# Planning phase: two-slot pipeline for the per-group block totals and bases, with PSUM evacuations and casts moved to ScalarE

A Trainium2 kernel in raw Bass, reviewed for correctness before it was run.

## The reference

~~~python
import numpy as np
import jax
import jax.numpy as jnp
def _softmax(x, axis=-1):
    return jax.nn.softmax(x, axis=axis)
def _gelu(x):
    return jax.nn.gelu(x, approximate=True)
def _silu(x):
    return jax.nn.silu(x)
def _sigmoid(x):
    return jax.nn.sigmoid(x)
def _layernorm(x, axis=-1, eps=1e-05):
    m = jnp.mean(x, axis=axis, keepdims=True)
    v = jnp.var(x, axis=axis, keepdims=True)
    return (x - m) / jnp.sqrt(v + eps)
def _scatter_add(tgt, idx, src, axis=0):
    return tgt.at[idx].add(src)
def _segment_sum(src, seg, n):
    return jax.ops.segment_sum(src, seg, n)
kernel_name = 'mk_gnn_resnorm_d1_gnn_r8_3e2c7a'
def setup_inputs(seed: int=0):
    np.random.seed(seed)
    _w = jnp.asarray
    def _rec_inputs():
        import jax
        import jax.numpy as jnp
        _gk = jax.random.key(seed)
        x = -0.000202 + 1 * jax.random.normal(jax.random.fold_in(_gk, 1), (12500, 128), jnp.float32)
        _s = jax.random.randint(jax.random.fold_in(_gk, 2), (200000,), 0, 12500, jnp.int32)
        _d = jax.random.randint(jax.random.fold_in(_gk, 3), (200000,), 0, 12500, jnp.int32)
        _loop = jnp.arange(12500, dtype=jnp.int32)
        src = jnp.concatenate([_s, _d, _loop])
        dst = jnp.concatenate([_d, _s, _loop])
        _o = jnp.argsort(dst, stable=True)
        src = src[_o]
        dst = dst[_o]
        return (x, src, dst)
    x, src, dst = _rec_inputs()
    def _L0_gnn_setup():
        import jax, jax.numpy as jnp
        import numpy as np
        N_NODES = 6250
        N_EDGES = 100000
        DIM = 128
        ATTN_DIM = 64
        key = jax.random.key(seed)
        ks = jax.random.split(key, 8)
        X = jax.random.normal(ks[0], (N_NODES, DIM), dtype=jnp.float32)
        edge_index = jax.random.randint(ks[1], (2, N_EDGES), 0, N_NODES, dtype=jnp.int64)
        s = 1.0 / np.sqrt(DIM)
        sa = 1.0 / np.sqrt(ATTN_DIM)
        Wq = jax.random.uniform(ks[2], (DIM, ATTN_DIM), jnp.float32, -s, s)
        Wk = jax.random.uniform(ks[3], (DIM, ATTN_DIM), jnp.float32, -s, s)
        Wphi = jax.random.uniform(ks[4], (ATTN_DIM,), jnp.float32, -sa, sa)
        Wy_w = jax.random.uniform(ks[5], (DIM, DIM), jnp.float32, -s, s)
        Wy_b = jax.random.uniform(ks[6], (DIM,), jnp.float32, -s, s)
        We = jax.random.uniform(ks[7], (ATTN_DIM, DIM), jnp.float32, -sa, sa)
        return {'X': X, 'edge_index': edge_index, 'Wq': Wq, 'Wk': Wk, 'Wphi': Wphi, 'Wy_w': Wy_w, 'Wy_b': Wy_b, 'We': We}
    _L0_gnn_all = _L0_gnn_setup()
    _L0_gnn_in = {k: v for k, v in _L0_gnn_all.items() if k in ('Wq', 'Wk', 'Wphi', 'Wy_w', 'Wy_b', 'We')}
    del _L0_gnn_all
    return {'x': x, 'src': src, 'dst': dst, 'L0_gnn_Wq': _L0_gnn_in['Wq'], 'L0_gnn_Wk': _L0_gnn_in['Wk'], 'L0_gnn_Wphi': _L0_gnn_in['Wphi'], 'L0_gnn_Wy_w': _L0_gnn_in['Wy_w'], 'L0_gnn_Wy_b': _L0_gnn_in['Wy_b'], 'L0_gnn_We': _L0_gnn_in['We']}
def reference(x, src, dst, L0_gnn_Wq, L0_gnn_Wk, L0_gnn_Wphi, L0_gnn_Wy_w, L0_gnn_Wy_b, L0_gnn_We):
    import jax
    import jax.numpy as jnp
    def _L0_gnn_ref(X, edge_index, Wq, Wk, Wphi, Wy_w, Wy_b, We):
        import jax, jax.numpy as jnp
        import numpy as np
        N_NODES = 6250
        N_EDGES = 100000
        DIM = 128
        ATTN_DIM = 64
        N = X.shape[0]
        src, dst = (edge_index[0], edge_index[1])
        q = (X @ Wq)[src]
        k = (X @ Wk)[dst]
        e = jnp.tanh(q + k)
        scores = e @ Wphi
        scores = scores - jnp.max(scores)
        exp_scores = jnp.exp(scores)
        denom = jax.ops.segment_sum(exp_scores, src, num_segments=N)
        alpha = exp_scores / (denom[src] + 1e-09)
        vy = (X @ Wy_w + Wy_b)[dst]
        ve = e @ We
        msg = alpha[:, None] * (vy + ve)
        out = jax.ops.segment_sum(msg, src, num_segments=N)
        return out
    edge_index = jnp.stack([src, dst])
    x = _layernorm(x + _L0_gnn_ref(x, edge_index, L0_gnn_Wq, L0_gnn_Wk, L0_gnn_Wphi, L0_gnn_Wy_w, L0_gnn_Wy_b, L0_gnn_We), axis=-1)
    return x
_drawn_inputs = setup_inputs
def setup_inputs(seed=0):
    import zlib
    import numpy as np
    out = dict(_drawn_inputs(seed))
    spreads = {}
    factors = {}
    for name, (base, spread) in spreads.items():
        noise = np.random.default_rng([zlib.crc32(name.encode()), seed]).standard_normal(out[name].shape)
        drawn = base * np.exp(spread * noise) if base else spread * noise
        out[name] = jnp.asarray(drawn.astype(out[name].dtype))
    for name, factor in factors.items():
        out[name] = (out[name] * factor).astype(out[name].dtype)
    return out
~~~

## The kernel before

This version passed the check below.

Parts that the change does not touch are left out, as marked.

~~~python
import concourse.bass as bass
from concourse import mybir
from contextlib import ExitStack
PARTS = 128
COLS = 64
UNIT = 4
PAIR = 2
UNITS_PER_PAIR = PAIR * PARTS // UNIT
UNITS_PER_ROW = COLS // UNIT
UNITS_PER_TILE = PARTS // UNIT
CHUNK = 16
PAIRS_PER_CHUNK = CHUNK // PAIR
LOOSE_BOUND = 30.0
FAR = 65536.0
SKIP = float(1 << 21)
class Counter:
    def __init__(self, sem):
        self.sem, self.value = sem, 0
    def add(self, by):
        self.value += by
        return (self, self.value)
class Queue:
# ... lines 23 to 40 left out
def gnn_program(nc, x, src, dst, Wq, Wk, Wphi, Wy_w, Wy_b, We, out):
    f32, i32, u32 = mybir.dt.float32, mybir.dt.int32, mybir.dt.uint32
    bf16, f16 = mybir.dt.bfloat16, mybir.dt.float16
    ALU, ACT, AX = mybir.AluOpType, mybir.ActivationFunctionType, mybir.AxisListType
    N, D = x.shape
    E = src.shape[0]
    A = Wq.shape[1]
    NB = -(-N // PARTS)
    LAST = N - (NB - 1) * PARTS
    NT = -(-E // PARTS)
    EW = E // PARTS
    EREST = E - EW * PARTS
    ROW = A + D
    SUMS = D + A + 1
    SLOT = ROW + A + 1
    TPG = min(NT, PARTS * COLS // PARTS, (PARTS * COLS - NB * (UNIT - 1)) // PARTS)
    NG = -(-NT // TPG)
# ... lines 58 to 60 left out
    NP = -(-max_pairs // PAIRS_PER_CHUNK) * PAIRS_PER_CHUNK
    NTS = NP * PAIR
    LU = NTS * UNITS_PER_TILE
    MAPC = 16
    assert NP <= PARTS * MAPC and N + 1 < 1 << 14 and NB * (UNIT - 1) < PARTS * COLS // 2
    NBL = 8
    NBH = -(-NB // NBL)
    assert TPG * NBL <= 512
    PB = 512 // NB
    GB = 4
    table = nc.dram_tensor("table", (N + 1, ROW), f32).ap()
    slist = nc.dram_tensor("sorted_list", (LU, UNIT), i32).ap()
    ctx = ExitStack()
    with ctx:
        def scope():
            return ExitStack()
        def sb(where, name, shape, dt):
            return where.enter_context(nc.sbuf_tensor(name, shape, dt))
        def sem(name):
            return Counter(ctx.enter_context(nc.semaphore(name)))
        bank = [ctx.enter_context(nc.psum_tensor(f"bank{i}", [PARTS, 512], f32)) for i in range(8)]
# ... lines 82 to 101 left out
        Q = {k: Queue() for k in ("sync", "gpsimd", "vector", "scalar", "tensor")}
        SP, PO, VE, AC, PE = (Q[k] for k in ("sync", "gpsimd", "vector", "scalar", "tensor"))
        po, ve, ac, pe = sem("pool_done"), sem("vector_done"), sem("scalar_done"), sem("tensor_done")
        fence_sems = {k: sem(f"fence_{k}") for k in Q}
        def V(build, *waits):
            return VE.put(build, [(ve, ve.value), *waits] if ve.value else waits, ve)
        def fence():
            for k, q in Q.items():
# ... lines 110 to 135 left out
        ZU = max(z for z in range(1, 65) if LU // PARTS % z == 0)
# ... lines 137 to 139 left out
        MANY = 1 << 20
        pads = None
        if EREST:
            VE.put(lambda e: e.memset(srcs[:, EW:NT], MANY), (), ve)
            pads = VE.put(lambda e: e.memset(dsts[:, EW:NT], 0), (), ve)
        for t_, a_ in ((srcs, src), (dsts, dst)):
            SP.put(lambda e, t_=t_, a_=a_: e.dma_start(t_[:, 0:EW], a_[0:EW * PARTS].rearrange("(p c) -> p c", p=PARTS)), (), el, 16)
# ... lines 147 to 153 left out
        tabx = sem("table_x_written")
        PO.put(lambda e: e.iota(row1[:, :], [[1, PARTS]], base=1, channel_multiplier=0,
                                allow_small_or_imprecise_dtypes=True), (), po)
        PO.put(lambda e: e.iota(part[:, :], [[0, 1]], base=1, channel_multiplier=1,
                                allow_small_or_imprecise_dtypes=True), (), po)
        iotas = PO.put(lambda e: e.iota(row1c[:, :, :], [[1, PARTS], [0, CHUNK]], base=1, channel_multiplier=0,
                                        allow_small_or_imprecise_dtypes=True), (), po)
        V(lambda e: e.tensor_scalar(identf[:, :], row1[:, :], part[:, :], None, ALU.is_equal), iotas)
        V(lambda e: e.tensor_scalar(identb[:, :], row1[:, :], part[:, :], None, ALU.is_equal))
        V(lambda e: e.tensor_scalar(before[:, :], row1[:, :], part[:, :], None, ALU.is_gt))
        V(lambda e: e.scalar_tensor_tensor(before_far[:, :], identf[:, :], FAR, before[:, :], ALU.mult, ALU.add))
        V(lambda e: e.memset(ones[:, :], 1.0))
        V(lambda e: e.memset(onesf[:, :], 1.0))
        V(lambda e: e.tensor_reduce(BOUND, phi[:, :], AX.X, ALU.add, apply_absolute_value=True), loaded)
        V(lambda e: e.tensor_scalar(NSHIFT, BOUND, -1.0, None, ALU.mult))
        V(lambda e: e.tensor_scalar(passes[:, :], BOUND[0:1, :], LOOSE_BOUND, 1.0, ALU.is_ge, ALU.add))
        consts = (ve, ve.value)
        V(lambda e: e.memset(row0[:, :], 0.0))
        V(lambda e: e.tensor_scalar(row0[:, 0:A], phi[0:1, :], 0.0, 60.0, ALU.is_lt, ALU.mult))
        row0_made = V(lambda e: e.tensor_scalar(row0[:, 0:A], row0[:, 0:A], -30.0, None, ALU.add))
        tab0 = sem("table_row_0_written")
        SP.put(lambda e: e.dma_start(table[0:1, :], row0[:, :]), (row0_made,), tab0, 16)
# ... lines 176 to 179 left out
        def zero_list():
            AC.put(lambda e: e.dma_start(slist.rearrange("(p r a) u -> p r (a u)", p=PARTS, a=ZU), spread(zeros[:, :], LU // PARTS // ZU, ZU * UNIT)),
                   (zeroed,), lz, 16)
        TX = 4
        def table_x(i):
            r0, r1 = N * i // TX, N * (i + 1) // TX
            if r1 > r0:
                AC.put(lambda e: e.dma_start(table[1 + r0:1 + r1, A:ROW], x[r0:r1, :]), (), tabx, 16)
        PO.put(lambda e: e.iota(rowt[:, :, :], [[1, max(NBH, NBL)], [0, TPG]], base=0, channel_multiplier=0,
                                allow_small_or_imprecise_dtypes=True), (), po)
        rows = PO.put(lambda e: e.iota(rowbc[:, :, :], [[1, NB], [0, CHUNK]], base=0, channel_multiplier=0,
                                       allow_small_or_imprecise_dtypes=True), (), po)
        S_ = srcs[:, :]
        D_ = dsts[:, :]
        tmp = sortd[:, :, :].rearrange("p g e -> p (g e)")[:, 0:NT]
        a = V(lambda e: e.tensor_scalar(tmp, S_, 7, None, ALU.logical_shift_right), (el, el.value))
        blk_made = AC.put(lambda e: e.activation(blk[:, :], tmp, ACT.Copy), (a,), ac)
        high = rec_lo[:, :].bitcast(i32)
        a = VE.put(lambda e: e.tensor_scalar(high, tmp, NBL.bit_length() - 1, None, ALU.logical_shift_right), (a,), ve)
        hi_made = AC.put(lambda e: e.activation(blk_hi[:, :], high, ACT.Copy), (a,), ac)
        V(lambda e: e.tensor_scalar(tmp, tmp, NBL - 1, None, ALU.bitwise_and), blk_made)
        lo_made = V(lambda e: e.tensor_copy(blk_lo[:, :], tmp))
        parts_made = (hi_made, lo_made)
        V(lambda e: e.tensor_scalar(S_, S_, PARTS - 1, None, ALU.bitwise_and))
        a = AC.put(lambda e: e.activation(D_, D_, ACT.Copy, scale=256.0, bias=257.0), some((el, el.value), pads), ac)
        V(lambda e: e.tensor_tensor(D_, D_, S_, ALU.add), a)
        a = V(lambda e: e.tensor_scalar(tmp, D_, 11, None, ALU.logical_shift_right))
        AC.put(lambda e: e.activation(rec_hi[:, :], tmp, ACT.Copy), (a,), ac)
        a = V(lambda e: e.tensor_scalar(D_, D_, 2047, None, ALU.bitwise_and))
        AC.put(lambda e: e.activation(rec_lo[:, :], D_, ACT.Copy), (a, hi_made), ac)
        V(lambda e: e.memset(starts[:, :, 0:1], 0.0))
        COUNT, TURNED = [bank[4], bank[5]], [bank[6], bank[7]]
        c_ = {}
        short = V(lambda e: e.memset(counts[:, NG - 1, :], 0.0)) if g_tiles[-1] < TPG else None
        def count_onehots(g):
            k, T, a = g % 3, g_tiles[g], g * TPG
            for hot_, number, n in ((hoth, blk_hi, NBH), (hotl, blk_lo, NBL)):
                c_["hot", g] = VE.put(lambda e, h=hot_, b=number, n=n: e.tensor_tensor(
                    h[:, k, :, 0:T], spread(b[:, a:a + T], n, T), rowt[:, 0:n, 0:T], ALU.is_equal),
                    some(c_.get(("count", g - 3)), rows, *parts_made), ve)
        def count_tiles(g):
            k, T, C = g % 3, g_tiles[g], COUNT[g % 2]
            for t in range(T):
                c_["count", g] = PE.put(lambda e, t=t: e.matmul(C[0:NBH, t * NBL:(t + 1) * NBL], hoth[:, k, :, t], hotl[:, k, :, t], start=True, stop=True),
                                        some(c_["hot", g], c_.get(("tiles", g - 2))), pe)
            c_["tiles", g] = AC.put(lambda e: e.activation(tiles_of[:, g % 2, 0:T * NBL], C[0:NBH, 0:T * NBL], ACT.Copy),
                                    some(c_["count", g], c_.get(("turned", g - 2))), ac)
        def count_turn(g):
            T, C = g_tiles[g], TURNED[g % 2]
            tv = tiles_of[:, g % 2, 0:T * NBL].rearrange("h (t l) -> h l t", l=NBL)
            for l in range(NBL):
                c_["turned", g] = PE.put(lambda e, l=l: e.matmul(C[0:T, l * NBH:(l + 1) * NBH], tv[:, l, :], identb[0:NBH, 0:NBH], start=True, stop=True),
                                         some(c_["tiles", g], c_.get(("counts", g - 2)), consts), pe)
            c_["counts", g] = AC.put(lambda e: e.activation(counts[0:T, g, :].rearrange("t (h l) -> t h l", l=NBL),
                                                            C[0:T, 0:NBL * NBH].rearrange("t (l h) -> t h l", h=NBH), ACT.Copy),
                                     some(c_["turned", g], short), ac)
        xl = [sem(f"x_loaded_{i}") for i in range(2)]
        ks = [sem(f"k_stored_{i}") for i in range(2)]
        q3v = q3[:, :].rearrange("p (b s f) -> p b s f", s=3, f=A)
        NQ = -(-NB // GB)
        n_ = {}
        def q_split(i):
            b0 = i * GB
            n = min(GB, NB - b0)
            return i % 2, b0, n, n if b0 + n < NB or LAST == PARTS else n - 1
        def node_load(i):
            s, b0, n, whole = q_split(i)
            waits = some(n_.get(("turn", i - 2)))
            if whole < n:
                waits = [VE.put(lambda e: e.memset(xin[:, s, whole, :], 0.0), waits, ve)]
            if whole:
                n_["load", i] = SP.put(lambda e: e.dma_start(
# ... lines 252 to 255 left out
        def node_turn(i):
            s, b0, n, whole = q_split(i)
            X = bank[s]
            for j in range(n):
                n_["turn", i] = PE.put(lambda e, j=j: e.transpose(X[:, j * PARTS:(j + 1) * PARTS], xin[:, s, j, :], identf[:, :]),
                                       some(n_["load", i], n_.get(("xT", i - 2)), consts), pe)
            n_["xT", i] = AC.put(lambda e: e.activation(xT[:, s, 0:n * PARTS], X[:, 0:n * PARTS], ACT.Copy),
                                 some(n_["turn", i], n_.get(("kq", i - 2))), ac)
        def node_product(i):
            s, b0, n, whole = q_split(i)
            B_ = bank[2 + s]
            for j in range(n):
                n_["kq", i] = PE.put(lambda e, j=j: e.matmul(B_[:, j * 2 * A:(j + 1) * 2 * A], xT[:, s, j * PARTS:(j + 1) * PARTS],
                                                             wkq[:, :], start=True, stop=True),
                                     some(n_["xT", i], n_.get(("kq_out", i - 2)), loaded), pe)
            kq = B_[:, 0:n * 2 * A].rearrange("p (b c) -> p b c", c=2 * A)
            n_["kq_out", i] = AC.put(lambda e: e.activation(kst[:, s, 0:n, :], kq, ACT.Copy),
                                     some(n_["kq", i], n_.get(("k_stored", i - 2)), n_.get(("q", i - 2))), ac)
            for w0, w, r in [(0, whole, PARTS)] * (whole > 0) + [(whole, 1, LAST)] * (whole < n):
                r0 = 1 + (b0 + w0) * PARTS
                n_["k_stored", i] = AC.put(lambda e, w0=w0, w=w, r=r, r0=r0: e.dma_start(
                    table[r0:r0 + (w - 1) * PARTS + r, 0:A].rearrange("(b p) f -> p b f", p=r),
                    kst[0:r, s, w0:w0 + w, 0:A]), (n_["kq_out", i],), ks[s], 16)
        def node_q0(i):
            s, b0, n, whole = q_split(i)
            n_["q0", i] = AC.put(lambda e: e.activation(q3v[:, b0:b0 + n, 0, :], kst[:, s, 0:n, A:2 * A], ACT.Copy), (n_["kq_out", i],), ac)
        def node_q1(i):
            s, b0, n, whole = q_split(i)
            n_["q", i] = VE.put(lambda e: e.tensor_tensor(rest[:, s, 0:n, :], kst[:, s, 0:n, A:2 * A], q3v[:, b0:b0 + n, 0, :], ALU.subtract),
                                some(n_["q0", i], n_.get(("q2", i - 2))), ve)
            n_["q1", i] = AC.put(lambda e: e.activation(q3v[:, b0:b0 + n, 1, :], rest[:, s, 0:n, :], ACT.Copy), (n_["q", i],), ac)
        def node_q2(i):
            s, b0, n, whole = q_split(i)
            n_["q2", i] = VE.put(lambda e: e.tensor_tensor(q3v[:, b0:b0 + n, 2, :], rest[:, s, 0:n, :], q3v[:, b0:b0 + n, 1, :], ALU.subtract),
                                 (n_["q1", i],), ve)
        N_STAGES = [(node_load, 0), (node_turn, 1), (node_product, 2), (node_q0, 2), (node_q1, 3), (node_q2, 4)]
        GPS = -(-NG // (NQ + 4))
        C_STAGES = [(count_onehots, 0), (count_turn, 2), (count_tiles, 1)]
        STEPS = max(-(-(NG + 2) // GPS), NQ + 4)
        for i in range(STEPS):
            for stage, lag in N_STAGES:
                if 0 <= i - lag < NQ:
                    stage(i - lag)
            for g in range(i * GPS, (i + 1) * GPS):
                for stage, lag in C_STAGES:
                    if 0 <= g - lag < NG:
                        stage(g - lag)
            if 1 <= i <= TX:
                table_x(i - 1)
            if i == 0:
                zero_list()
        for i in range(STEPS, TX + 1):
            table_x(i - 1)
        SP.put(None, [(c, c.value) for c in (*xl, *ks)])
        AC.put(None, [(lz, 16)])
        fence()
        early.close()
        NE = NB + 1
        UPG = PARTS * UNITS_PER_ROW
        plan = scope()
        basei = sb(plan, "base_int", [PARTS, 3, PB, NB], i32)
        toti = basei[:, 0, :, :]
        unit_row = sb(plan, "unit_number_row", [PARTS, UPG], f16)
        unit_no = sb(plan, "unit_number", [PARTS, UNITS_PER_ROW], f32)
        ge = sb(plan, "unit_at_or_past_start", [PARTS, 2, UPG], f16)
        map_ge = sb(plan, "pair_past_block", [PARTS, MAPC, NB], bf16)
        stepi = sb(plan, "steps_int", [PARTS, 3, NG], i32)
        steph = sb(plan, "step_parts", [PARTS, NG, 2], f16)
        destf = sb(plan, "unit_destinations_f32", [PARTS, NG * UNITS_PER_ROW], f32)
        pair_no = sb(plan, "pair_number", [PARTS, MAPC], f32)
        bmf = sb(plan, "pair_block", [PARTS, MAPC], f32)
        minus = sb(plan, "minus_the_one_before", [PARTS, PARTS], f32)
        rowp = sb(plan, "row_block_pairs", [PARTS, 3, NB], f32)
        colf = sb(plan, "col_starts_units", [PARTS, 6, NG], f32)
        colp = sb(plan, "col_block_pairs", [PARTS, 4], f32)
        colpi = sb(plan, "col_block_pairs_int", [PARTS, 1], i32)
        colph = sb(plan, "col_block_pairs_f16", [PARTS, 1], f16)
        PO.put(lambda e: e.iota(unit_row[:, :], [[1, UPG]], base=0, channel_multiplier=0,
                                allow_small_or_imprecise_dtypes=True), (), po)
        PO.put(lambda e: e.iota(unit_no[:, :], [[1, UNITS_PER_ROW]], base=0, channel_multiplier=UNITS_PER_ROW,
                                allow_small_or_imprecise_dtypes=True), (), po)
        UNIT_BITS, UPP_BITS = UNIT.bit_length() - 1, UNITS_PER_PAIR.bit_length() - 1
        nos = PO.put(lambda e: e.iota(pair_no[:, :], [[1, MAPC]], base=0, channel_multiplier=MAPC,
                                      allow_small_or_imprecise_dtypes=True), (), po)
        assert UNIT == 1 << UNIT_BITS and UNITS_PER_PAIR == 1 << UPP_BITS
        TOT, BASE = bank[6], bank[7]
        tot_free = base_free = counted = (ac, ac.value)
        for g0 in range(0, NG, PB):
            m = min(PB, NG - g0)
            flat_c = counts[0:TPG, g0:g0 + m, 0:NB]
            v3 = lambda ap, m=m: ap[:, 0:m * NB].rearrange("p (g b) -> p g b", b=NB)
            a = PE.put(lambda e, f=flat_c, m=m: e.matmul(TOT[:, 0:m * NB], ones[0:TPG, :], f, start=True, stop=True), some(counted, tot_free), pe)
            b = PE.put(lambda e, f=flat_c, m=m: e.matmul(BASE[0:TPG, 0:m * NB], before[0:TPG, 0:TPG], f, start=True, stop=True), some(base_free), pe)
            tot_free = V(lambda e, m=m, v3=v3: e.tensor_scalar(toti[:, 0:m, :], v3(TOT[:, :]), float(UNIT - 1), None, ALU.add), a)
            V(lambda e, m=m: e.tensor_scalar(toti[:, 0:m, :], toti[:, 0:m, :], UNIT_BITS, None, ALU.logical_shift_right))
            V(lambda e, m=m, g0=g0: e.tensor_copy(units[:, g0:g0 + m, :], toti[:, 0:m, :]))
            unit_made = ve.value
            for g in range(g0, g0 + m):
                VE.put(lambda e, g=g: e.tensor_tensor_scan(starts[:, g, 1:NE], units[:, g, :], units[:, g, :], 0.0, ALU.add, ALU.bypass),
                       [(ve, unit_made)], ve)
            base_free = V(lambda e, m=m, g0=g0, v3=v3: e.scalar_tensor_tensor(
                basei[0:TPG, 0, 0:m, :], starts[0:TPG, g0:g0 + m, 0:NB], float(UNIT), v3(BASE[0:TPG, :]), ALU.mult, ALU.add), b)
            V(lambda e, m=m: e.tensor_scalar(basei[0:TPG, 1, 0:m, :], basei[0:TPG, 0, 0:m, :], -PARTS, None, ALU.bitwise_and))
            V(lambda e, m=m: e.tensor_scalar(basei[0:TPG, 2, 0:m, :], basei[0:TPG, 0, 0:m, :], PARTS - 1, None, ALU.bitwise_and))
            V(lambda e, m=m, g0=g0: e.tensor_copy(base[0:TPG, :, g0:g0 + m, :], basei[0:TPG, 1:3, 0:m, :]))
        COLB = bank[4]
        for g in range(NG):
            PE.put(lambda e, g=g: e.matmul(COLB[0:NE, g:g + 1], starts[0:1, g, :], ones[0:1, 0:1], start=True, stop=True), [(ve, ve.value)], pe)
            a = PE.put(lambda e, g=g: e.matmul(COLB[0:NB, NG + g:NG + g + 1], units[0:1, g, :], ones[0:1, 0:1], start=True, stop=True), (), pe)
        cstart, cunit, cupto, cdelta, cstep = (colf[:, i, :] for i in range(5))
        V(lambda e: e.tensor_copy(cstart[0:NE], COLB[0:NE, 0:NG]), a)
        V(lambda e: e.tensor_copy(cunit[0:NB], COLB[0:NB, NG:2 * NG]))
        V(lambda e: e.tensor_tensor_scan(cupto[0:NB], cunit[0:NB], cunit[0:NB], 0.0, ALU.add, ALU.bypass))
        V(lambda e: e.tensor_scalar(colpi[0:NB, :], cupto[0:NB, NG - 1:NG], float(UNITS_PER_PAIR - 1), None, ALU.add))
        V(lambda e: e.tensor_scalar(colpi[0:NB, :], colpi[0:NB, :], UPP_BITS, None, ALU.logical_shift_right))
        a = V(lambda e: e.tensor_copy(colph[0:NB, :], colpi[0:NB, :]))
        a = PE.put(lambda e: e.matmul(BASE[0:NB, 0:1], before[0:NB, 0:NB], colph[0:NB, :], start=True, stop=True), (a, base_free), pe)
        V(lambda e: e.tensor_scalar(colp[0:NB, 0:1], BASE[0:NB, 0:1], float(UNITS_PER_PAIR), None, ALU.mult), a)
        V(lambda e: e.tensor_tensor(cdelta[0:NB], cupto[0:NB], cunit[0:NB], ALU.subtract))
        V(lambda e: e.tensor_tensor(cdelta[0:NB], cdelta[0:NB], cstart[0:NB], ALU.subtract))
        V(lambda e: e.tensor_scalar(cdelta[0:NB], cdelta[0:NB], colp[0:NB, 0:1], None, ALU.add))
        V(lambda e: e.tensor_scalar(minus[:, :], row1[:, :], -1.0, part[:, :], ALU.add, ALU.is_equal))
        a = V(lambda e: e.tensor_tensor(minus[:, :], identf[:, :], minus[:, :], ALU.subtract))
        a = PE.put(lambda e: e.matmul(TOT[0:NE, 0:NG], minus[0:NB, 0:NE], cdelta[0:NB], start=True, stop=True), (a, tot_free), pe)
        V(lambda e: e.tensor_scalar(colp[:, 1:2], part[:, :], float(NE), SKIP, ALU.is_equal, ALU.mult))
        V(lambda e: e.tensor_scalar(cstep[0:NE], TOT[0:NE, 0:NG], colp[0:NE, 1:2], None, ALU.add), a)
        V(lambda e: e.tensor_copy(stepi[0:NE, 0, :], cstep[0:NE]))
        V(lambda e: e.tensor_scalar(stepi[0:NE, 1, :], stepi[0:NE, 0, :], 2047, None, ALU.bitwise_and))
        V(lambda e: e.tensor_scalar(stepi[0:NE, 2, :], stepi[0:NE, 0, :], 11, None, ALU.arith_shift_right))
        V(lambda e: e.tensor_copy(steph[0:NE, :, :].rearrange("p g s -> p s g"), stepi[0:NE, 1:3, :]))
        step_made = ve.value
        GH = 512 // (2 * UNITS_PER_ROW)
        DEST = bank[0:4]
        assert NG <= 4 * GH and UPG <= 2048
        ge_free = [None] * 2
        for g in range(NG):
            k = g % 2
            a = VE.put(lambda e, g=g, k=k: e.tensor_scalar(ge[0:NE, k, :], unit_row[0:NE, :], cstart[0:NE, g:g + 1], None, ALU.is_ge),
                       some(ge_free[k], nos, (ve, step_made)), ve)
            gv = ge[0:NE, k, :].rearrange("b (p j) -> b p j", j=UNITS_PER_ROW)
            for j in range(UNITS_PER_ROW):
                o = 2 * (g % GH * UNITS_PER_ROW + j)
                ge_free[k] = PE.put(lambda e, g=g, j=j, o=o, gv=gv: e.matmul(
                    DEST[g // GH][:, o:o + 2], gv[:, :, j], steph[0:NE, g, :], start=True, stop=True), (a,), pe)
        for h in range(-(-NG // GH)):
            m = min(GH, NG - h * GH)
            dv = DEST[h][:, 0:m * UNITS_PER_ROW * 2].rearrange("p (g j s) -> p g j s", g=m, s=2)
            df = destf[:, h * GH * UNITS_PER_ROW:(h * GH + m) * UNITS_PER_ROW].rearrange("p (g j) -> p g j", g=m)
            di = dest[:, h * GH * UNITS_PER_ROW:(h * GH + m) * UNITS_PER_ROW].rearrange("p (g j) -> p g j", g=m)
            V(lambda e, dv=dv, df=df, m=m: e.scalar_tensor_tensor(df, dv[:, :, :, 1], 2048.0, spread(unit_no[:, :], m, UNITS_PER_ROW), ALU.mult, ALU.add),
              *some(*ge_free))
            V(lambda e, dv=dv, df=df, di=di: e.tensor_tensor(di, df, dv[:, :, :, 0], ALU.add))
        tot, pairs, pend = (rowp[:, i, :] for i in range(3))
        toti2 = toti[:, 0, :]
        V(lambda e: e.tensor_reduce(tot, units[:, :, :].rearrange("p g b -> p b g"), AX.X, ALU.add))
        V(lambda e: e.tensor_scalar(toti2, tot, float(UNITS_PER_PAIR - 1), None, ALU.add))
        V(lambda e: e.tensor_scalar(toti2, toti2, UPP_BITS, None, ALU.logical_shift_right))
        V(lambda e: e.tensor_copy(pairs, toti2))
        V(lambda e: e.tensor_tensor_scan(pend, pairs, pairs, 0.0, ALU.add, ALU.bypass))
        V(lambda e: e.tensor_copy(used[:, :], pend[0:1, NB - 1:NB]))
        V(lambda e: e.tensor_tensor(map_ge[:, :, :], pair_no[:, :].rearrange("p (j a) -> p j a", a=1).to_broadcast([PARTS, MAPC, NB]),
                                    spread(pend, MAPC, NB), ALU.is_ge), nos)
        V(lambda e: e.tensor_reduce(bmf[:, :], map_ge[:, :, :], AX.X, ALU.add))
        V(lambda e: e.tensor_scalar(bmf[:, :], bmf[:, :], float(NB - 1), None, ALU.min))
        V(lambda e: e.tensor_scalar(bmap[:, 0, :], bmf[:, :], float(3 * A), None, ALU.mult))
        V(lambda e: e.tensor_scalar(bmap[:, 1, :], bmf[:, :], float(SUMS), None, ALU.mult))
        fence()
        plan.close()
        late = scope()
        NHC = -(-TPG // CHUNK)
        hot = sb(late, "block_onehots", [PARTS, 2, NHC, NB, CHUNK], bf16)
        hotr = sb(late, "row_onehots", [PARTS, 2, PARTS, CHUNK], bf16)
        hotc = sb(late, "col_onehots", [PARTS, 2, COLS, CHUNK], bf16)
        recc = sb(late, "col_records", [PARTS, 2, 2, COLS, CHUNK], f16)
        pos = sb(late, "places", [PARTS, 2, TPG], f32)
        posi = sb(late, "places_int", [PARTS, TPG], i32)
        prc = sb(late, "place_row_col_int", [PARTS, 2, TPG], i32)
        prow = sb(late, "place_row", [PARTS, 2, TPG], bf16)
        pcol = sb(late, "place_col", [PARTS, 2, TPG], bf16)
        shi = sb(late, "record_high_out", [PARTS, COLS], f32)
        relu = sb(late, "relu_out", [PARTS, 4, NB], bf16)
        near = sb(late, "one_minus_far", [PARTS, 1], f32)
        bias_of = sb(late, "place_bias", [PARTS, TPG], f32)
        def scalar_has(g, c, t0):
            return t0 == c * CHUNK and c < NHC - 1
        V(lambda e: e.memset(bias_of[:, :], -FAR))
        for c in range(NHC - 1):
            V(lambda e, t0=c * CHUNK: e.memset(bias_of[:, t0:t0 + min(PB, CHUNK)], -1.0))
        near_made = V(lambda e: e.memset(near[:, :], 1.0 - FAR))
        relu_n, relu_done, summed = [0], [None] * 4, {}
        hot_made, hot_free = {}, {}
        def make_hot(g, c):
            m = min(CHUNK, g_tiles[g] - c * CHUNK)
            a = g * TPG + c * CHUNK
            hot_made[g, c] = VE.put(lambda e: e.tensor_tensor(
                hot[:, g % 2, c, :, 0:m], spread(blk[:, a:a + m], NB, m), rowbc[:, :, 0:m], ALU.is_equal),
                some(hot_free.get((g - 2, c))), ve)
        PL = {VE: [bank[0], bank[1], bank[2], bank[7]], AC: [bank[3], bank[4]]}
        pl_free = {VE: [None] * 4, AC: [None] * 2}
        pl_n = {VE: 0, AC: 0}
        split_done, prow_free = {}, {}
        def place(g, c):
            T = min(g_tiles[g], (c + 1) * CHUNK)
            for t0 in range(c * CHUNK, T, PB):
                m = min(PB, T - t0)
                E_ = AC if scalar_has(g, c, t0) else VE
                k = pl_n[E_] % len(PL[E_])
                pl_n[E_] += 1
                P = PL[E_][k]
                for t in range(t0, t0 + m):
                    o = P[:, (t - t0) * NB:(t - t0 + 1) * NB]
                    sel = identb[0:TPG, t:t + 1].to_broadcast([TPG, PARTS])
                    PE.put(lambda e, o=o, sel=sel: e.matmul(o, sel, base[0:TPG, 0, g, :], start=True, stop=False),
                           some(pl_free[E_][k]), pe)
                    PE.put(lambda e, o=o, sel=sel: e.matmul(o, sel, base[0:TPG, 1, g, :], start=False, stop=False), (), pe)
                    placed = PE.put(lambda e, o=o, t=t: e.matmul(o, before_far[:, :], hot[:, g % 2, c, :, t - c * CHUNK], start=False, stop=True),
                                    (hot_made[g, c],), pe)
                if E_ is AC:
                    for t in range(t0, t0 + m):
                        w = relu_n[0] % len(relu_done)
                        relu_n[0] += 1
                        pl_free[AC][k] = relu_done[w] = AC.put(lambda e, P=P, t=t, t0=t0, w=w: e.activation(
                            relu[:, w, :], P[:, (t - t0) * NB:(t - t0 + 1) * NB], ACT.Relu, bias=near[:, :], accum_out=pos[:, g % 2, t:t + 1]),
                            some(placed, split_done.get(g - 2), relu_done[w], near_made), ac)
                    summed[g] = pl_free[AC][k]
                    continue
                pl_free[VE][k] = VE.put(lambda e, P=P, t0=t0, m=m: e.tensor_reduce(
                    pos[:, g % 2, t0:t0 + m], P[:, 0:m * NB].rearrange("p (t b) -> p t b", b=NB), AX.X, ALU.max),
                    some(placed, split_done.get(g - 2)), ve)
            hot_free[g, c] = placed
        def split_places(g):
            T = g_tiles[g]
            V(lambda e: e.tensor_tensor(posi[:, 0:T], pos[:, g % 2, 0:T], bias_of[:, 0:T], ALU.add), *some(summed.get(g)))
            V(lambda e: e.tensor_scalar(prc[:, 0, 0:T], posi[:, 0:T], COLS.bit_length() - 1, None, ALU.arith_shift_right))
            V(lambda e: e.tensor_scalar(prc[:, 1, 0:T], posi[:, 0:T], COLS - 1, None, ALU.bitwise_and))
            V(lambda e: e.tensor_scalar(prow[:, g % 2, 0:T], prc[:, 0, 0:T], 1.0, None, ALU.add))
            split_done[g] = V(lambda e: e.tensor_scalar(pcol[:, g % 2, 0:T], prc[:, 1, 0:T], 1.0, None, ALU.add))
        OUTP = [bank[5], bank[6]]
        outp_free = [None] * 2
# ... lines 495 to 497 left out
        def make_records(g, c):
            m = min(CHUNK, g_tiles[g] - c * CHUNK)
            a = g * TPG + c * CHUNK
            cols = slice(c * CHUNK, c * CHUNK + m)
            k = n_chunk[0] % 2
            n_chunk[0] += 1
            b = VE.put(lambda e: e.tensor_tensor(hotc[:, k, :, 0:m], spread(pcol[:, g % 2, cols], COLS, m), row1c[:, 0:COLS, 0:m], ALU.is_equal),
                       some(rec_free[k], split_done[g]), ve)
            VE.put(lambda e: e.tensor_tensor(hotr[:, k, :, 0:m], spread(prow[:, g % 2, cols], PARTS, m), row1c[:, :, 0:m], ALU.is_equal), (), ve)
            hi = VE.put(lambda e: e.tensor_tensor(recc[:, k, 0, :, 0:m], hotc[:, k, :, 0:m], spread(rec_hi[:, a:a + m], COLS, m), ALU.mult), (b,), ve)
            for t in range(m):
                rec_made[g, c] = AC.put(lambda e, t=t: e.activation(recc[:, k, 1, :, t], hotc[:, k, :, t], ACT.Copy, scale=rec_lo[:, a + t:a + t + 1]),
                             some(b, rec_free[k]), ac)
            rec_made[g, c] = (rec_made[g, c], hi, k)
        def add_records(g, c):
            T = g_tiles[g]
            O = OUTP[g % 2]
            lo_, hi, k = rec_made[g, c]
            for t in range(min(CHUNK, T - c * CHUNK)):
                last = PE.put(lambda e, t=t: e.matmul(O[:, 0:2 * COLS], hotr[:, k, :, t], recc[:, k, :, :, t],
                                                      start=c + t == 0, stop=c * CHUNK + t == T - 1), some(hi, lo_, outp_free[g % 2]), pe)
            rec_free[k] = last
            if c == -(-T // CHUNK) - 1:
                gather_hi[g] = AC.put(lambda e: e.activation(shi[:, :], O[:, 0:COLS], ACT.Copy, scale=2048.0),
                                      some(last, outp_free[(g - 1) % 2]), ac)
        def merge_and_move(g):
            O = OUTP[g % 2]
            done = outp_free[g % 2] = VE.put(lambda e: e.tensor_tensor(sortd[:, g, :], shi[:, :], O[:, COLS:2 * COLS], ALU.add), (gather_hi[g],), ve)
            for j in range(UNITS_PER_ROW):
                o = g * UNITS_PER_ROW + j
                PO.put(lambda e, j=j, o=o: e.indirect_dma_start(
                    slist, bass.IndirectOffsetOnAxis(ap=dest[:, o:o + 1].bitcast(u32), axis=0),
                    sortd[:, g, j * UNIT:(j + 1) * UNIT], None, bounds_check=LU - 1, oob_is_err=False), (done,), move, 16)
        owed = []
        def pay():
# ... lines 533 to 563 left out
        lists = scope()
        gidx = sb(lists, "dst_rows", [PARTS, NTS], i32)
        lo = sb(lists, "src_in_block", [PARTS, NTS], bf16)
        lof = sb(lists, "src_in_block_f32", [PARTS, NTS], f32)
        score = sb(lists, "scores", [PARTS, NTS], f32)
        RING = 6
# ... lines 570 to 575 left out
        rows_sb = sums[:, 0:-(-NTS // PARTS) * PARTS]
        vi = score[:, :].bitcast(i32)
        NR = -(-NTS // PARTS)
        rw, rrest = NTS // PARTS, NTS % PARTS
        ll = sem("list_loaded")
        flat = slist.rearrange("(t a) u -> t (a u)", a=UNITS_PER_TILE)
        if rrest:
            z = VE.put(lambda e: e.memset(rows_sb[:, rw * PARTS:NR * PARTS], 0.0), (), ve)
            SP.put(lambda e: e.dma_start(rows_sb[0:rrest, rw * PARTS:NR * PARTS].bitcast(i32), flat[rw * PARTS:NTS, :]), (z,), ll, 16)
        if rw:
            SP.put(lambda e: e.dma_start(rows_sb[:, 0:rw * PARTS].rearrange("p (k e) -> p k e", e=PARTS).bitcast(i32),
                                         flat[0:rw * PARTS, :].rearrange("(k p) e -> p k e", p=PARTS)), (), ll, 16)
        V(lambda e: e.tensor_copy(rows_sb, rows_sb.bitcast(i32)), (ll, ll.value))
        LB = [bank[6], bank[7]]
# ... lines 590 to 611 left out
        QK, OT, SM = [bank[0], bank[1]], [bank[2], bank[3]], [bank[4], bank[5]]
# ... lines 613 to 637 left out
        def turn(p):
            c, k = p // PAIRS_PER_CHUNK, p // PAIRS_PER_CHUNK % 2
            O = OT[p % 2][:, 0:PARTS].bitcast(bf16)
# ... lines 641 to 690 left out
        NC = NP // PAIRS_PER_CHUNK
        FIRST_ASKED = min(NC, -(-sure_pairs // PAIRS_PER_CHUNK) + 1)
# ... lines 693 to 700 left out
        STAGES = [(gather, 0), (turn, 1), (qk, 2), (scores, 3), (total, 5), (scores2, 3), (accumulate, 6), (weigh, 4)]
# ... lines 702 to 730 left out
        FB = 2
        FX, FR = 4, 3
# ... lines 733 to 746 left out
        TT, NUM = [bank[0], bank[1]], [bank[2], bank[3]]
        TE = A + 1
# ... lines 749 to 815 left out
        NF = -(-NB // FB)
        F_STAGES = [(f_load, 0), (f_turn, 2), (f_product, 3), (f_invert, 5), (f_stats, 4), (f_residual, 3), (f_norm, 5), (f_aggregate, 4)]
# ... lines 818 to 889 left out
_INS = ["x", "src", "dst", "L0_gnn_Wq", "L0_gnn_Wk", "L0_gnn_Wphi", "L0_gnn_Wy_w", "L0_gnn_Wy_b", "L0_gnn_We"]
def kernel(**inputs):
# ... lines 892 to 896 left out
    for name in _INS:
        a = np.ascontiguousarray(inputs[name])
        arrays[f"in_{name}"] = a
        args.append(nc.dram_tensor(f"in_{name}", a.shape, mybir.dt.from_np(a.dtype), kind="ExternalInput").ap())
    shape = arrays["in_x"].shape
    args.append(nc.dram_tensor("out", shape, mybir.dt.float32, kind="ExternalOutput").ap())
# ... lines 903 to 906 left out
~~~

## The change

The planning loop turns per-tile block counts into unit counts, unit starts and tile bases, PB groups at a time, and nearly all of it ran as one serial chain on VectorE. The new version alternates two slots of PSUM banks and two slots of `toti` and `basei`. It hands the evacuation of the totals and the casts into `units` and `base` to ScalarE, and lets the scans read the integer totals directly. Dependencies between trips are kept in the dictionary `b_`, keyed by stage and trip, so that each slot is taken again only after its readers of two trips earlier.

~~~diff
--- before.py
+++ after.py
@@ -312,10 +312,10 @@
         early.close()
         NE = NB + 1
         UPG = PARTS * UNITS_PER_ROW
         plan = scope()
-        basei = sb(plan, "base_int", [PARTS, 3, PB, NB], i32)
-        toti = basei[:, 0, :, :]
+        basei = sb(plan, "base_int", [PARTS, 2, 3, PB, NB], i32)
+        toti = sb(plan, "run_totals", [PARTS, 2, PB, NB], i32)
         unit_row = sb(plan, "unit_number_row", [PARTS, UPG], f16)
         unit_no = sb(plan, "unit_number", [PARTS, UNITS_PER_ROW], f32)
         ge = sb(plan, "unit_at_or_past_start", [PARTS, 2, UPG], f16)
         map_ge = sb(plan, "pair_past_block", [PARTS, MAPC, NB], bf16)
@@ -337,31 +337,38 @@
         UNIT_BITS, UPP_BITS = UNIT.bit_length() - 1, UNITS_PER_PAIR.bit_length() - 1
         nos = PO.put(lambda e: e.iota(pair_no[:, :], [[1, MAPC]], base=0, channel_multiplier=MAPC,
                                       allow_small_or_imprecise_dtypes=True), (), po)
         assert UNIT == 1 << UNIT_BITS and UNITS_PER_PAIR == 1 << UPP_BITS
+        TOTS, BASES = [bank[6], bank[0]], [bank[7], bank[1]]
+        b_ = {}
+        counted = (ac, ac.value)
+        for n, g0 in enumerate(range(0, NG, PB)):
+            k, m = n % 2, min(PB, NG - g0)
+            flat_c = counts[0:TPG, g0:g0 + m, 0:NB]
+            T_, B_ = TOTS[k], BASES[k]
+            v3 = lambda ap, m=m: ap[:, 0:m * NB].rearrange("p (g b) -> p g b", b=NB)
+            a = PE.put(lambda e, f=flat_c, m=m, T_=T_: e.matmul(T_[:, 0:m * NB], ones[0:TPG, :], f, start=True, stop=True), some(counted, b_.get(("tot", n - 2))), pe)
+            b = PE.put(lambda e, f=flat_c, m=m, B_=B_: e.matmul(B_[0:TPG, 0:m * NB], before[0:TPG, 0:TPG], f, start=True, stop=True), some(b_.get(("base", n - 2))), pe)
+            a = b_["tot", n] = AC.put(lambda e, m=m, v3=v3, k=k, T_=T_: e.activation(toti[:, k, 0:m, :], v3(T_[:, :]), ACT.Copy, bias=float(UNIT - 1)),
+                                      some(a, b_.get(("starts", n - 2)), b_.get(("units", n - 2))), ac)
+            a = VE.put(lambda e, m=m, k=k: e.tensor_scalar(toti[:, k, 0:m, :], toti[:, k, 0:m, :], UNIT_BITS, None, ALU.logical_shift_right), (a,), ve)
+            b_["units", n] = AC.put(lambda e, m=m, g0=g0, k=k: e.activation(units[:, g0:g0 + m, :], toti[:, k, 0:m, :], ACT.Copy), (a,), ac)
+            for g in range(g0, g0 + m):
+                b_["starts", n] = VE.put(lambda e, g=g, g0=g0, k=k: e.tensor_tensor_scan(
+                    starts[:, g, 1:NE], toti[:, k, g - g0, :], toti[:, k, g - g0, :], 0.0, ALU.add, ALU.bypass), (a,), ve)
+            b_["base", n] = V(lambda e, m=m, g0=g0, v3=v3, k=k, B_=B_: e.scalar_tensor_tensor(
+                basei[0:TPG, k, 0, 0:m, :], starts[0:TPG, g0:g0 + m, 0:NB], float(UNIT), v3(B_[0:TPG, :]), ALU.mult, ALU.add),
+                *some(b, b_.get(("parts", n - 2))))
+            a = b_["base", n]
+            for part_, mask in ((1, -PARTS), (2, PARTS - 1)):
+                a2 = VE.put(lambda e, m=m, k=k, part_=part_, mask=mask: e.tensor_scalar(
+                    basei[0:TPG, k, part_, 0:m, :], basei[0:TPG, k, 0, 0:m, :], mask, None, ALU.bitwise_and), (a,), ve)
+            b_["parts", n] = AC.put(lambda e, m=m, g0=g0, k=k: e.activation(base[0:TPG, :, g0:g0 + m, :], basei[0:TPG, k, 1:3, 0:m, :], ACT.Copy), (a2,), ac)
         TOT, BASE = bank[6], bank[7]
-        tot_free = base_free = counted = (ac, ac.value)
-        for g0 in range(0, NG, PB):
-            m = min(PB, NG - g0)
-            flat_c = counts[0:TPG, g0:g0 + m, 0:NB]
-            v3 = lambda ap, m=m: ap[:, 0:m * NB].rearrange("p (g b) -> p g b", b=NB)
-            a = PE.put(lambda e, f=flat_c, m=m: e.matmul(TOT[:, 0:m * NB], ones[0:TPG, :], f, start=True, stop=True), some(counted, tot_free), pe)
-            b = PE.put(lambda e, f=flat_c, m=m: e.matmul(BASE[0:TPG, 0:m * NB], before[0:TPG, 0:TPG], f, start=True, stop=True), some(base_free), pe)
-            tot_free = V(lambda e, m=m, v3=v3: e.tensor_scalar(toti[:, 0:m, :], v3(TOT[:, :]), float(UNIT - 1), None, ALU.add), a)
-            V(lambda e, m=m: e.tensor_scalar(toti[:, 0:m, :], toti[:, 0:m, :], UNIT_BITS, None, ALU.logical_shift_right))
-            V(lambda e, m=m, g0=g0: e.tensor_copy(units[:, g0:g0 + m, :], toti[:, 0:m, :]))
-            unit_made = ve.value
-            for g in range(g0, g0 + m):
-                VE.put(lambda e, g=g: e.tensor_tensor_scan(starts[:, g, 1:NE], units[:, g, :], units[:, g, :], 0.0, ALU.add, ALU.bypass),
-                       [(ve, unit_made)], ve)
-            base_free = V(lambda e, m=m, g0=g0, v3=v3: e.scalar_tensor_tensor(
-                basei[0:TPG, 0, 0:m, :], starts[0:TPG, g0:g0 + m, 0:NB], float(UNIT), v3(BASE[0:TPG, :]), ALU.mult, ALU.add), b)
-            V(lambda e, m=m: e.tensor_scalar(basei[0:TPG, 1, 0:m, :], basei[0:TPG, 0, 0:m, :], -PARTS, None, ALU.bitwise_and))
-            V(lambda e, m=m: e.tensor_scalar(basei[0:TPG, 2, 0:m, :], basei[0:TPG, 0, 0:m, :], PARTS - 1, None, ALU.bitwise_and))
-            V(lambda e, m=m, g0=g0: e.tensor_copy(base[0:TPG, :, g0:g0 + m, :], basei[0:TPG, 1:3, 0:m, :]))
+        tot_free = base_free = b_["parts", n]
         COLB = bank[4]
         for g in range(NG):
-            PE.put(lambda e, g=g: e.matmul(COLB[0:NE, g:g + 1], starts[0:1, g, :], ones[0:1, 0:1], start=True, stop=True), [(ve, ve.value)], pe)
+            PE.put(lambda e, g=g: e.matmul(COLB[0:NE, g:g + 1], starts[0:1, g, :], ones[0:1, 0:1], start=True, stop=True), [(ve, ve.value), base_free], pe)
             a = PE.put(lambda e, g=g: e.matmul(COLB[0:NB, NG + g:NG + g + 1], units[0:1, g, :], ones[0:1, 0:1], start=True, stop=True), (), pe)
         cstart, cunit, cupto, cdelta, cstep = (colf[:, i, :] for i in range(5))
         V(lambda e: e.tensor_copy(cstart[0:NE], COLB[0:NE, 0:NG]), a)
         V(lambda e: e.tensor_copy(cunit[0:NB], COLB[0:NB, NG:2 * NG]))
@@ -405,9 +412,9 @@
             V(lambda e, dv=dv, df=df, m=m: e.scalar_tensor_tensor(df, dv[:, :, :, 1], 2048.0, spread(unit_no[:, :], m, UNITS_PER_ROW), ALU.mult, ALU.add),
               *some(*ge_free))
             V(lambda e, dv=dv, df=df, di=di: e.tensor_tensor(di, df, dv[:, :, :, 0], ALU.add))
         tot, pairs, pend = (rowp[:, i, :] for i in range(3))
-        toti2 = toti[:, 0, :]
+        toti2 = toti[:, 0, 0, :]
         V(lambda e: e.tensor_reduce(tot, units[:, :, :].rearrange("p g b -> p b g"), AX.X, ALU.add))
         V(lambda e: e.tensor_scalar(toti2, tot, float(UNITS_PER_PAIR - 1), None, ALU.add))
         V(lambda e: e.tensor_scalar(toti2, toti2, UPP_BITS, None, ALU.logical_shift_right))
         V(lambda e: e.tensor_copy(pairs, toti2))
~~~

## The check

The check is the build for the chip, then a run in the instruction-level simulator with its race detector on. The run must end, and the outputs must be finite and agree with the reference within bounds. The ways it can end:

A. it passes
B. a data race: two accesses to the same memory (SBUF, PSUM or DRAM) that nothing orders, a PSUM bank conflict among them
C. a semaphore race: a wait that different increments can meet, or an increment or clear that is not ordered with a wait and can change what the wait sees
D. deadlock or hang: instructions wait on each other for ever, whether the build finds the cycle, the simulator stops, or the run times out
E. NaN or inf turns up in an output or on the way
F. wrong values: finite, but they differ from the reference by more than the check allows
G. a read of memory that was never written or still holds another tile's data, or an access out of bounds
H. the build refuses the kernel: no space, an operand or instruction that the hardware rules do not allow, or a check of the builder such as low-precision accumulation
I. the chip stops the program with an error

## The review, before the run

Sizes: N=12500 gives NB=98 and LAST=84. E=412500 gives NT=3223, TPG=61, NG=53 and PB=5. The loop makes 11 trips, n=0..10, the last with m=3 and k=0.

**PSUM.** Slot 0 is banks 6 and 7, slot 1 is banks 0 and 1.
- The totals matmul waits for `b_.get(("tot", n - 2))`, the ScalarE read of the same bank.
- The base matmul waits for `b_.get(("base", n - 2))`, the VectorE read of its bank.
- In the first two trips these are None, but a `fence()` ends all earlier use of the banks.
- T_ and B_ are different banks, so ScalarE and VectorE never read one bank together. That matters because the Trainium skill's PSUM page makes any two engines on one bank and quadrant a collision.
- Later, `DEST = bank[0:4]` takes banks 0 and 1 again. PE has by then waited for `base_free` in the COLB matmuls. `base_free` is the ScalarE value of parts 10, later than tot 9, and those matmuls also wait on `ve.value`, which covers base 9.
- Bank 6 is written again after `tot_free`. Bank 7 is written again after `base_free`, and parts 10 waits for the masks, which wait for base 10.

**`toti`.** The ScalarE write of trip n waits for PE, for `("starts", n - 2)` (last scan) and for `("units", n - 2)` (the cast). The VectorE shift waits for that write. The cast and the scans both wait for the shift and only read. The Trainium skill's VectorE page says the pipeline drain does not make a same-engine read-after-write safe. Here every scan carries `(a,)`, the shift's own count.

**`toti2 = toti[:, 0, 0, :]`.** This reuses slot 0, whose last ScalarE reader is the cast of trip 10. VectorE writes it only after `cstart` waited for PE, and PE waited for parts 10, which follows that cast in the ScalarE count. It is ordered transitively.

**`basei`.** The base op uses V, so it waits for every earlier VectorE op, including the masks that read plane 0. It also waits for parts n-2, the ScalarE reader of planes 1 and 2. Both masks wait for base n. The parts cast waits only for the second mask, but that `ve` count includes the first mask's increment.

**`units`, `starts`, `base`.** `units` is now written by ScalarE, and its readers were formerly covered by `ve`. The COLB matmuls gained `base_free`, which is past every units cast. The later `tensor_reduce` over `units` inherits that order through PE. `base` is read only after the next fence.

**Deadlock.** ScalarE runs tot, units, parts; VectorE runs shift, scans, base, masks. Within a trip, waits go forward from PE to tot to shift to scans to base to masks to parts. Across trips they go only back to n-2. No cycle exists.

**Closures.** The deferred lambdas bind m, k, g, g0, v3, T_, B_, part_ and mask as defaults. `a` and `n` are used only when waits are built.

**Space.** `basei` grows from 5880 to 11760 bytes per partition and `toti` adds 3920. The plan scope comes to about 38.5 KB. The `late` scope that follows `plan.close()` already needs about 48.5 KB over the same persistent tensors, so the plan fits.

**Operands and numerics.** ScalarE Copy with an immediate bias and int32 output already appears on `D_`; int32 input to a 16-bit output already appears on `blk`. The `base` cast has three free dimensions at most, with matching shapes [61, 2, m, 98]. All values are small exact integers. The cast no longer comes before the scan, but the numbers are the same.

**Least trusted place.** `tensor_tensor_scan` now takes int32 inputs where it took `units`. The Trainium skill's VectorE page says integers are converted to fp32 and are exact below 2^24, and the totals are at most a few thousand. The remaining doubt is a dtype check in the builder, and the notes show no such check. The three-dimensional ScalarE pattern is a smaller doubt of the same kind.

Chances: A 88%, B 3%, C 1%, D 1%, E 1%, F 2%, G 1%, H 3%, I 0%.

Forecast: A.

## The result

The version passed the check.

## An earlier try

An earlier version of this change failed with a data race:

~~~text
RaceCondition: Single-core race (core 0)
READ(run_units) without proper synchronization with prior op WRITE(run_units) which is Activation instruction #274, but this READ is only synchronized with Activation instructions through #273.
Prior Instruction I-48104 : ACT Activation wait:S[vector_done]>=272 out=[dt.float16@run_units_set+4900:[[5194, 128], [1, 294]]] in=[dt.int32@run_totals_set:[[980, 128], [1, 294]], 0, 1, 0] func=ActivationFunctionType.Copy  update:S[scalar_done]++1
Current Instruction I-68641 :  PE Matmult out=[dt.float32@bank4_set+103:[[512, 98], [1, 1]]] in=[dt.bfloat16@ones_set:[[128, 1], [1, 1]], dt.float16@run_units_set+4900:[[5194, 1], [1, 98]]] start_tensor_calc=True stop_tensor_calc=True tile_size=(32, 128) tile_position=(0, 0)  update:S[tensor_done]++1
~~~

From that version to this one:

~~~diff
--- before.py
+++ after.py
@@ -361,19 +361,19 @@
             a = b_["base", n]
             for part_, mask in ((1, -PARTS), (2, PARTS - 1)):
                 a2 = VE.put(lambda e, m=m, k=k, part_=part_, mask=mask: e.tensor_scalar(
                     basei[0:TPG, k, part_, 0:m, :], basei[0:TPG, k, 0, 0:m, :], mask, None, ALU.bitwise_and), (a,), ve)
             b_["parts", n] = AC.put(lambda e, m=m, g0=g0, k=k: e.activation(base[0:TPG, :, g0:g0 + m, :], basei[0:TPG, k, 1:3, 0:m, :], ACT.Copy), (a2,), ac)
         TOT, BASE = bank[6], bank[7]
         tot_free = base_free = b_["parts", n]
         COLB = bank[4]
         for g in range(NG):
-            PE.put(lambda e, g=g: e.matmul(COLB[0:NE, g:g + 1], starts[0:1, g, :], ones[0:1, 0:1], start=True, stop=True), [(ve, ve.value)], pe)
+            PE.put(lambda e, g=g: e.matmul(COLB[0:NE, g:g + 1], starts[0:1, g, :], ones[0:1, 0:1], start=True, stop=True), [(ve, ve.value), base_free], pe)
             a = PE.put(lambda e, g=g: e.matmul(COLB[0:NB, NG + g:NG + g + 1], units[0:1, g, :], ones[0:1, 0:1], start=True, stop=True), (), pe)
         cstart, cunit, cupto, cdelta, cstep = (colf[:, i, :] for i in range(5))
         V(lambda e: e.tensor_copy(cstart[0:NE], COLB[0:NE, 0:NG]), a)
         V(lambda e: e.tensor_copy(cunit[0:NB], COLB[0:NB, NG:2 * NG]))
         V(lambda e: e.tensor_tensor_scan(cupto[0:NB], cunit[0:NB], cunit[0:NB], 0.0, ALU.add, ALU.bypass))
         V(lambda e: e.tensor_scalar(colpi[0:NB, :], cupto[0:NB, NG - 1:NG], float(UNITS_PER_PAIR - 1), None, ALU.add))
         V(lambda e: e.tensor_scalar(colpi[0:NB, :], colpi[0:NB, :], UPP_BITS, None, ALU.logical_shift_right))
         a = V(lambda e: e.tensor_copy(colph[0:NB, :], colpi[0:NB, :]))
         a = PE.put(lambda e: e.matmul(BASE[0:NB, 0:1], before[0:NB, 0:NB], colph[0:NB, :], start=True, stop=True), (a, base_free), pe)
~~~

## Which parts matter

Each of these was run through the same check:

- the change without its part at lines 316 to 317 (from `basei = sb(plan, "base_int", [PARTS, 3, PB, NB], i32)`) of the kernel before: was refused by the build ("IndexError: too many indices for AP: access pattern is 3-dimensional, but 4 were indexed /   line 910, in kernel: gnn_program(nc, *args) /   line 416, in gnn_program: toti2 = toti[:, 0, 0, :]")
- the change without its part at lines 341 to 363 (from `TOT, BASE = bank[6], bank[7]`) of the kernel before: was refused by the build ("IndexError: slice (Some(0), Some(5), None) for dimension 1 is out of range [0, 2] for [128, 2, 5, 98] /   line 881, in _: play("vector", e) /   line 827, in play: q.run(engine)")
- the change without its part at lines 409 to 409 (from `toti2 = toti[:, 0, :]`) of the kernel before: was refused by the build ("AssertionError: tensor_scalar free size mismatch: AP[0] has 490 elements per partition, AP[1] has 98 elements per partition /   line 888, in _: play("vector", e) /   line 834, in play: q.run(engine)")

## Why

The earlier try decides the main question. It differs from the passing version by one wait, on the matmul `COLB[0:NE, g:g + 1], starts[0:1, g, :]`.

**The units read.** Before the change, VectorE wrote `units`, so `[(ve, ve.value)]` covered PE's read. The change gives that write to ScalarE: `b_["units", n] = AC.put(... e.activation(units[:, g0:g0 + m, :], ...)`.

The refused accesses can be counted out. NB is 98, NG is 53 and PB is 5, so there are 11 trips, the last with m=3. The write at offset 4900 with 294 elements is 50·98 and 3·98, which is trip 10. The read's output column 103 is `NG + g`, so g=50.

The tool says PE was ordered only through Activation #273, while the write is #274. In code order ScalarE runs tot, units, parts, so the instruction just before units 10 is tot 10. The VectorE shift of trip 10 waits for tot 10, which is how the `ve` wait reached #273. No VectorE instruction ahead of the COLB matmuls waited for that cast, because the scans now read `toti` and not `units`.

The passing version adds `base_free`, which is `b_["parts", n]` with n left at 10. It lies after units 10 in the ScalarE count, so one wait covers every cast. The second matmul of each pair still has `()` and relies on the first matmul in front of it on PE.

**Reuse of `toti`.** The ScalarE write waits for `b_.get(("starts", n - 2))`, the last scan of the slot. The same order also follows from ScalarE's queue: parts n-1 stands in front of this write and waits for a VectorE count past those scans. The shift waits for the write, and the cast and scans wait for the shift.

**`basei`.** The base op waits for `("parts", n - 2)`. Parts waits for `a2`, the count of the second mask. Waiting for the first mask's count would leave plane 2 unordered.

**PSUM.** From the third trip on, each matmul waits for the reader of its own bank two trips back. Later PE writes to banks 0, 1, 6 and 7 follow the COLB matmuls. The first of each pair carries `ve.value` and `base_free`, past every reader in the loop.

**`toti2`.** VectorE overwrites slot 0 only after `cstart` has waited for PE, and PE has waited for parts 10. That is after units 10, the slot's last ScalarE reader.

**Numbers.** A group holds at most 61·128 = 7808 edges, so a block has at most (7808+3)>>2 = 1952 units. The message shows `units` as float16, which holds integers of that size exactly. The scan therefore sees the same integers in `toti` as it did in `units`.

**The runs with a part left out.** All three were refused by the build for shape reasons. Old buffers meet `toti[:, 0, 0, :]` with three dimensions. The old loop slices a dimension of size 2 with 0:5. The old `toti2` has 490 elements against 98. They show that buffers, loop and `toti2` must change together, and nothing about ordering.

**Not settled.** Slips in the other waits are not run; what is said of them is read from the code, and some of them are implied by other waits. No run shows whether the change saves time.

## On a chip

The pass covers the simulator's model only. The Trainium skill's "TensorE: Matmul & The Clock Gate" says PE may pull a weight load ahead of in-flight matmuls. In this code `units` is the stationary operand of a matmul with no wait of its own, and the page does not say whether such a load can pass a matmul still held at a semaphore.

## The review in hindsight

The forecast was right, and the step that decided it was the paragraph on `units`: "`units` is now written by ScalarE, and its readers were formerly covered by `ve`. The COLB matmuls gained `base_free`, which is past every units cast." The earlier try failed on exactly that read, with exactly that wait missing. The review tied the new writer engine to the old wait and checked that parts 10 follows units 10 in the ScalarE count.

It placed least trust in the int32 inputs of `tensor_tensor_scan`, on the ground that the builder might check dtypes. The build did not refuse it, and the ordering of `units` proved the tighter spot. The review also relied on `()` on the second COLB matmul without naming it: that read is ordered because the first matmul of the pair, which has the wait, stands in front of it on PE.

## What to carry to other kernels

When a write moves to another engine, list every reader of that buffer, including those outside the edited loop, and check that each is ordered after the new engine's write, by its own wait on that engine's counter or through an instruction that has one. A wait on the old engine covers the new writer only as far as the old engine had waited for it, directly or through another engine; in the earlier try that reached #273, one short of the write at #274. Changing a consumer to read the source directly, as the scans do here, can remove the link that carried such an order.
